# A change to a kernel

A Trainium2 kernel in raw Bass for eight cores. Each change is traced through the code before it is run; then its result is given, and at the end why.

## The inputs

The reference program's inputs, by name, type and shape, before any split over the cores:

~~~text
x: float32 [32, 64, 256]
ctx_2048: float32 [32, 64, 256]
L0_xattn_gamma: float32 [64]
L0_xattn_beta: float32 [64]
L0_xattn_Wq: float32 [512, 64]
L0_xattn_bq: float32 [512]
L0_xattn_Wkv: float32 [1024, 64]
L0_xattn_bkv: float32 [1024]
L0_xattn_Wo: float32 [64, 512]
L0_xattn_bo: float32 [64]
L1_xattn_ln1_w: float32 [256]
L1_xattn_ln1_b: float32 [256]
L1_xattn_ln2_w: float32 [256]
L1_xattn_ln2_b: float32 [256]
L1_xattn_maa_x: float32 [256]
L1_xattn_maa_w: float32 [256]
L1_xattn_maa_k: float32 [256]
L1_xattn_maa_v: float32 [256]
L1_xattn_maa_r: float32 [256]
L1_xattn_maa_g: float32 [256]
L1_xattn_maa_w1: float32 [256, 160]
L1_xattn_maa_w2: float32 [5, 32, 256]
L1_xattn_time_decay: float32 [256]
L1_xattn_decay_w1: float32 [256, 64]
L1_xattn_decay_w2: float32 [64, 256]
L1_xattn_faaaa: float32 [32, 8, 1]
L1_xattn_Wr: float32 [256, 256]
L1_xattn_Wk: float32 [256, 256]
L1_xattn_Wv: float32 [256, 256]
L1_xattn_Wg: float32 [256, 256]
L1_xattn_Wo: float32 [256, 256]
L1_xattn_gn_w: float32 [256]
L1_xattn_gn_b: float32 [256]
L1_xattn_fmaa_k: float32 [256]
L1_xattn_fmaa_r: float32 [256]
L1_xattn_fWk: float32 [256, 256]
L1_xattn_fWr: float32 [256, 256]
L1_xattn_fWv: float32 [256, 256]
~~~

## The kernel

This version passes the check below. Parts that the changes do not touch are left out, as marked.

~~~python
import numpy as np
import concourse.bass as bass
from concourse import mybir
from concourse.alu_op_type import AluOpType as ALU
from contextlib import ExitStack
from typing import Callable, NamedTuple
FP32 = mybir.dt.float32
FR = mybir.dt.float32r
BF16 = mybir.dt.bfloat16
ACT = mybir.ActivationFunctionType
CORES = 8
B_ALL, L, C = 32, 64, 256
B = B_ALL // CORES
P = 128
PAIRS = B // 2
CC = 64
HP = 4
H = 2 * HP
QT = C // P
UNITS = B * HP
T = B * L
TT = T // P
CT = C // P
HS = 8
MAA = 5
MD = 32
DD = 64
EPS = 1e-5
VECTORS = ["ln1_w", "ln1_b", "ln2_w", "ln2_b", "maa_x", "maa_w", "maa_k", "maa_v", "maa_r", "maa_g",
           "time_decay", "faaaa", "gn_w", "gn_b", "fmaa_k", "fmaa_r"]
SQUARES = ["Wr", "Wk", "Wv", "Wg", "Wo", "fWk", "fWr", "fWv"]
# ... lines 32 to 38 stand in the diff
    at, out = 0, {}
    for name, width in fields:
        out[name] = (at, width)
# ... lines 42 to 46 left out
def build(nc, dram):
    with ExitStack() as es:
        def sb(name, shape, dtype=FP32):
# ... lines 50 to 52 left out
        shared = Shared(nc, es, sb, sem)
        first = attention(nc, sb, sem, shared, dram)
        second = rwkv(nc, sb, sem, shared, dram)
# ... lines 56 to 82 left out
class Shared:
    def __init__(self, nc, es, sb, sem):
        self.psum = es.enter_context(nc.psum_tensor("psum", [P, 8 * 512], FP32))
        self.banks = [self.psum[:, b * 512:(b + 1) * 512] for b in range(8)]
        self.params = sb("params_sb", [P, WIDTH])
        self.X = sb("X", [P, PAIRS, C])
        self.ident = sb("ident", [P, P])
        self.eps = sb("eps", [P, 1])
# ... lines 91 to 93 left out
        self.norm1 = Norm(sb, sem, "time")
# ... lines 95 to 101 left out
        self.low_input = sem("low_input")
        self.low_product = sem("low_product")
    def par(self, name, *dims):
        at, width = OFF[name]
        v = self.params[:, at:at + width]
        return v.rearrange("p (a b) -> p a b", a=dims[0]) if dims else v
    def keep_clock(self, nc, bank, n):
        for _ in range(n):
            nc.tensor.matmul(bank[:, :], self.idle[:, 0:P], self.idle[:, :], start=True, stop=True)
class Norm:
    def __init__(self, sb, sem, name):
# ... lines 113 to 116 left out
        self.xa = sb("xa_" + name, [P, CT, B, L + 1])
# ... lines 118 to 123 left out
        self.turned = sem("turned_" + name)
        self.affine_done = sem("affine_done_" + name)
        self.state_in = sem("state_in_" + name)
        self.diff_done = sem("diff_done_" + name)
    def moments(self, nc, dve, X, j):
        nc.vector.bn_stats(self.stat[:, j, :], X[:, j, :]).then_inc(self.stats_done, 1)
        dve.wait_ge(self.stats_done, j + 1)
        nc.vector.bn_aggr(self.mom[:, j, :], self.stat[:, j, :]).then_inc(self.moments_done, 1)
    def inverse_std(self, nc, act, eps, j):
        act.wait_ge(self.moments_done, j + 1)
        nc.scalar.activation(self.rstd[:, j:j + 1], self.mom[:, j, 1:2], ACT.Ln, bias=eps[:, 0:1])\
            .then_inc(self.log_done, 1)
        act.wait_ge(self.log_done, j + 1)
        nc.scalar.activation(self.rstd[:, j:j + 1], self.rstd[:, j:j + 1], ACT.Exp, scale=-0.5)\
            .then_inc(self.rstd_done, 1)
    def normalise(self, nc, dve, X, j):
        dve.wait_ge(self.rstd_done, j + 1)
        nc.vector.tensor_scalar(self.xh[:, j, :], X[:, j, :], self.mom[:, j, 0:1], self.rstd[:, j:j + 1],
                                ALU.subtract, ALU.mult).then_inc(self.normalised, 1)
    def turn(self, nc, pe, banks, ident, tokens):
        for j in tokens:
            pe.wait_ge(self.normalised, j + 1)
            for c in range(CT):
                ins = nc.tensor.transpose(banks[c][:, j * P:(j + 1) * P], self.xh[:, j, c * P:(c + 1) * P],
                                          ident[:, :])
                if j == tokens[-1]:
                    ins.then_inc(self.turned, 1)
    def tokens_before(self, c, tokens):
        return by_sample(self.sx[:, c, :])[:, tokens, :], self.xa[:, c, tokens, 0:L], self.xa[:, c, tokens, 1:L + 1]
    def affine(self, nc, act, banks, weight, bias, samples, done=0):
        for c in range(CT):
            act.wait_ge(self.turned, done + c + 1)
            nc.scalar.activation(self.xa[:, c, samples, 1:L + 1], by_sample(banks[c][:, 0:T])[:, samples, :],
# ... lines 157 to 163 stand in the diff
def by_sample(t):
    return t.rearrange("p (b l) -> p b l", l=L)
PAIR_SAMPLES = [slice(0, 2), slice(2, 4)]
def low_inputs(nc, dve, shared, pair):
    N1 = shared.norm1
    samples, done = PAIR_SAMPLES[pair], CT * pair
    for c in range(CT):
        N1.diff(nc, dve, c, samples, done)
    for c in range(CT):
        dve.wait_ge(N1.diff_done, done + c + 1)
        difference, _, token = N1.tokens_before(c, samples)
        nc.vector.scalar_tensor_tensor(by_sample(shared.xx[:, c, :])[:, samples, :], difference,
                                       shared.par("maa_x")[:, c:c + 1], token, ALU.mult, ALU.add)\
            .then_inc(shared.low_input, 1)
def low_products(nc, pe, shared, pair, low_banks):
    maa_w1 = shared.par("maa_w1", CT)
    for bank, cols in zip(low_banks, (slice(0, P), slice(P, P + MD))):
        for ci in range(CT):
            pe.wait_ge(shared.low_input, CT * pair + ci + 1)
            ins = nc.tensor.matmul(bank, maa_w1[:, ci, cols], shared.xx[:, ci, pair * P:(pair + 1) * P],
                                   start=ci == 0, stop=ci == CT - 1)
        ins.then_inc(shared.low_product, 1)
def attention(nc, sb, sem, shared, dram):
    banks, X, ident, norm1 = shared.banks, shared.X, shared.ident, shared.norm1
# ... lines 188 to 195 left out
    HALF = [slice(0, CC), slice(CC, P)]
# ... lines 197 to 219 left out
    turned = banks[4:6]
# ... lines 221 to 229 left out
    def both_scores(g):
        first = shared.psum[:, 4 * (g % 2) * C:4 * (g % 2 + 1) * C]
# ... lines 232 to 266 left out
    probs_ready = sem("probs_ready")
# ... lines 268 to 289 left out
        for half in range(2):
# ... lines 291 to 299 left out
    def gpsimd(pool):
        pool.wait_ge(loaded0[2], 16)
        nc.gpsimd.tensor_copy(ident[:, :], par0("ident")).then_inc(ident_copied, 1)
        def normalise(g, h):
            s = g % 2
            pool.wait_ge(recip_ready, 2 * g + h + 1)
            for q in range(QT):
                n = 2 * h + q
                row = probs[:, g % PROBS, h, q, :]
                nc.gpsimd.tensor_scalar(row, row, recip[:, s, n:n + 1], 1.0, ALU.mult, ALU.mult)\
                    .then_inc(norm_ready, 1)
        for g in range(UNITS):
# ... lines 312 to 327 left out
            if g > UNITS // 2 and g % 2:
                per_unit = HS // (UNITS // 4)
                first = (g - UNITS // 2) // 2 * per_unit
# ... lines 331 to 333 left out
    def vector(dve):
# ... lines 335 to 372 left out
        def invert_sums(g, h):
            s, cols = g % 2, slice(2 * h, 2 * h + 2)
            dve.wait_ge(probs_ready, 4 * g + 2 * h + 2)
            nc.vector.reciprocal(recip[:, s, cols], sums[:, s, cols]).then_inc(recip_ready, 1)
        def take(kind, n):
            bank = product_banks(kind, n)
# ... lines 379 to 383 left out
            elif kind == "ln":
                dve.wait_ge(norm1.turned, CT)
                nc.vector.tensor_scalar(norm1.xa[:, 1, PAIR_SAMPLES[0], 1:L + 1], by_sample(bank[1][:, 0:P]),
                                        shared.par("ln1_w")[:, 1:2], shared.par("ln1_b")[:, 1:2], ALU.mult, ALU.add)\
                    .then_inc(norm1.affine_done, 1)
            else:
                dve.wait_ge(z_full, n + 1)
                nc.vector.tensor_copy(z[:, n, 1, :, :], by_head(bank[1])).then_inc(z_by_dve, 1)
        def take_pT(g):
# ... lines 393 to 395 left out
            nc.vector.tensor_copy(row_half(g, 1), blocks(turned[1])).then_inc(pT_by_dve, 1)
        def add_residual(m, part):
            i, s = divmod(m, 2)
            rows = HALF[s]
            if part == 0:
                dve.wait_ge(attended, HP * (m + 1))
                nc.vector.scalar_tensor_tensor(X[rows, i, :], acc[s][0:CC], out_bias[rows, 0:1], X[rows, i, :],
                                               ALU.add, ALU.add).then_inc(first_added, 1)
            else:
                dve.wait_ge(first_added, m + 1)
                nc.vector.tensor_tensor(X[rows, i, :], acc[s][CC:P], X[rows, i, :], ALU.add)\
                    .then_inc(residual_added, 1)
# ... lines 408 to 413 left out
        nc.vector.tensor_tensor(out_bias[:, :], par0("bo"), bias_out, ALU.add).then_inc(out_bias_ready, 1)
# ... lines 415 to 421 left out
        for g in range(UNITS):
# ... lines 423 to 425 left out
            if g in IN_SLOT:
                take(*IN_SLOT[g])
# ... lines 428 to 449 stand in the diff
            act.dma_start(p0[:, cols], dram["params0_dram"][:, cols]).then_inc(loaded0[part], 16)
        act.preload_act_table_set("natural_log_exp_and_others")
        act.wait_ge(eps_set, 1)
        act.wait_ge(gn_vars, 1)
        nc.scalar.activation(rstd[:, :], block_var, ACT.Ln, bias=shared.eps[:, 0:1]).then_inc(gn_log, 1)
        act.wait_ge(gn_log, 1)
        nc.scalar.activation(rstd[:, :], rstd[:, :], ACT.Exp, scale=-0.5).then_inc(gn_rstd, 1)
        act.wait_ge(qk_folded, 1)
        nc.scalar.activation(wqk[:, :, 0, :], qk_fold[0], ACT.Copy, scale=SCALE).then_inc(wqk_by_act, 1)
        act.wait_ge(qq_bias_ready, 2)
        def exps(g, h):
# ... lines 461 to 464 left out
            for q in range(QT):
                n = 2 * h + q
                nc.scalar.activation(probs[:, g % PROBS, h, q, :], scores(g, h)[:, q * C:(q + 1) * C], ACT.Exp,
                                     bias=neg_max[:, s, n:n + 1], accum_out=sums[:, s, n:n + 1])\
                    .then_inc(probs_ready, 1)
        def take(kind, n):
            bank = product_banks(kind, n)
# ... lines 472 to 476 left out
            elif kind == "ln":
                act.wait_ge(norm1.turned, CT)
                nc.scalar.activation(norm1.xa[:, 0, PAIR_SAMPLES[0], 1:L + 1], by_sample(bank[0][:, 0:P]),
                                     ACT.Identity, scale=shared.par("ln1_w")[:, 0:1],
                                     bias=shared.par("ln1_b")[:, 0:1]).then_inc(norm1.affine_done, 1)
            else:
                act.wait_ge(z_full, n + 1)
                nc.scalar.copy(z[:, n, 0, :, :], by_head(bank[0])).then_inc(z_by_act, 1)
        def take_pT(g):
# ... lines 486 to 488 left out
            nc.scalar.copy(row_half(g, 0), blocks(turned[0])).then_inc(pT_by_act, 1)
# ... lines 490 to 500 left out
        for g in range(UNITS):
# ... lines 502 to 504 left out
            if 0 < g < UNITS - 1:
                exps(g + 1, 0)
            if g in IN_SLOT:
                take(*IN_SLOT[g])
            if 0 < g < UNITS - 1:
# ... lines 510 to 517 stand in the diff
        pe.wait_ge(loaded0[0], 16)
        pe.wait_ge(stats_done, 2 * PAIRS)
        nc.tensor.matmul(block_mean, block, moments[:, :, 0], start=True, stop=True).then_inc(gn_means, 1)
        shared.keep_clock(nc, turned[1], 2)
        pe.wait_ge(loaded0[1], 16)
        for v in range(HP):
            for h, copy in HALF_PAIRS:
                ins = nc.tensor.matmul(qk_fold[h][HALF[copy], v, :], wq[HALF[h], v, :], wk[HALF[h], v, :],
                                       start=True, stop=True)
        ins.then_inc(qk_folded, 1)
        pe.wait_ge(gn_offsets, 3)
        nc.tensor.matmul(block_var, block, spread[:, :], start=True, stop=True).then_inc(gn_vars, 1)
        for v in range(HP):
            for rows in HALF:
                ins = nc.tensor.matmul(bias_fold[rows, v, :], wk[:, v, :], bq[:, v, :], start=True, stop=True)
        ins.then_inc(bias_folded, 1)
        shared.keep_clock(nc, turned[1], 6)
        def wait_taken(kind, n):
            if kind == "ln":
                pe.wait_ge(norm1.affine_done, CT)
# ... lines 538 to 540 left out
        def product(kind, n):
            bank = product_banks(kind, n)
            if kind == "qq":
# ... lines 544 to 548 left out
                for s in range(2):
                    ins = nc.tensor.matmul(bank[s][:, 0:C], wqk[HALF[s], v, :, :], xn[HALF[s], p, :],
                                           start=True, stop=True)
                ins.then_inc(qq_full, 1)
            elif kind == "ln":
                norm1.turn(nc, pe, bank, ident, [0])
            else:
# ... lines 556 to 558 left out
                for k in range(QT):
                    ins = nc.tensor.matmul(bank[k][:, :], cd[HALF[k], n, k * P:(k + 1) * P], wz[HALF[k], :, :, :],
                                           start=True, stop=True)
                ins.then_inc(z_full, 1)
        def score(g):
# ... lines 564 to 574 left out
            for q in range(QT):
                for h in range(2):
                    ins = nc.tensor.matmul(scores(g, h)[:, q * C:(q + 1) * C],
# ... lines 578 to 580 left out
        def turn(g):
            if g == 0:
                pe.wait_ge(ident_copied, 1)
                wait_taken("z", 0)
            else:
                pe.wait_ge(pT_by_act, g)
                pe.wait_ge(pT_by_dve, g)
            if g in IN_SLOT:
                wait_taken(*IN_SLOT[g])
            for h in range(2):
                pe.wait_ge(norm_ready, 4 * g + 2 * h + 2)
                for k in range(QT):
                    for q in range(QT):
                        for r, rows in enumerate(HALF):
                            ins = nc.tensor.transpose(blocks(turned[r])[:, (h * QT + k) * QT + q, :],
                                                      probs[rows, g % PROBS, h, q, k * P:(k + 1) * P],
                                                      ident[rows, rows])
            ins.then_inc(turned_ready, 1)
        def attend(g):
            m, v = divmod(g, HP)
            if g == 0:
                pe.wait_ge(qq_by_dve, HP)
            if v == 0:
                pe.wait_ge(z_by_act, m + 1)
                pe.wait_ge(z_by_dve, m + 1)
                if m > 1:
                    pe.wait_ge(residual_added, m - 1)
            pe.wait_ge(pT_by_act, g + 1)
            pe.wait_ge(pT_by_dve, g + 1)
            for k in range(QT):
                for h in range(2):
                    ins = nc.tensor.matmul(acc[m % 2][HALF[h]], z[:, m, k, 2 * v + h, :], pT[:, g % 2, h, k, :],
                                           start=v == 0 and k == 0, stop=v == HP - 1 and k == QT - 1,
                                           skip_group_check=True)
            ins.then_inc(attended, 1)
# ... lines 616 to 626 left out
        for v in range(HP):
            for h, copy in HALF_PAIRS:
                ins = nc.tensor.matmul(z_fold[h][HALF[copy], v, :], wv[HALF[h], v, :], wo[HALF[h], v, :],
                                       start=True, stop=True)
        ins.then_inc(z_folded, 1)
        score(1)
        pe.wait_ge(probs_ready, 4)
# ... lines 634 to 640 left out
        for g in range(UNITS):
            m, v = divmod(g, HP)
            if g + 2 < UNITS:
                score(g + 2)
            if g in IN_SLOT:
# ... lines 646 to 671 stand in the diff
    low1 = sb("low1", [P, T])
    low2 = sb("low2", [MD, T])
    xj = [sb(f"xj{j}", [P, CT, T]) for j in range(MAA)]
    dh = sb("dh", [DD, T])
    we = sb("we", [P, CT, T])
    r, k, v1, g, uk, own, yd, sq, rstd = (
        sb(n, [P, CT, T]) for n in ("r", "k", "v1", "g", "uk", "own", "yd", "sq", "group_rstd"))
    vhi, vlo = (sb(n, [P, CT, T], FR) for n in ("vhi", "vlo"))
# ... lines 680 to 682 left out
    s = sb("s", [P, RING, T])
    rs = sb("rs", [P, RING, T])
    spread_copy = sb("spread_copy", [P, 2, T])
# ... lines 686 to 692 stand in the diff
             "rs_by_pool", "rs_by_dve", "rs_summed", "squared", "group_var", "group_log", "group_rstd",
             "scaled", "gated", "output_product", "residual_added", "affine_by_dve",
             "key_input", "receptance_input", "key_product",
             "key_relu", "key_squared", "receptance_product", "receptance_tanh", "value_product", "value_gated",
             "output_ready", "stored"]
# ... lines 698 to 710 stand in the diff
    v_banks = [bank[2], bank[3]]
    var_bank = [banks[5][:, 0:T], banks[5][:, T:2 * T]]
    output_bank = [bank[2], bank[3]]
    key_bank, receptance_bank = [bank[4], bank[5]], [bank[0], bank[1]]
# ... lines 715 to 721 stand in the diff
    KV_BY_POOL = (3, 6, 9, 12)
    SPREADS = [0, 1, 3, 2, 4, 6, 5, 7, 9, 8, 10, 12, 11, 13, 14, 15]
    def spread_bank(n):
        return v_banks[SPREADS.index(n) % VRING]
    def kv_before(n):
        return sum(1 for m in range(n + 1) if m not in KV_BY_POOL)
    def wait_spread_taken(engine, n):
        if n in KV_BY_POOL:
            engine.wait_ge(S["spread_copied"], KV_BY_POOL.index(n) + 1)
        else:
            engine.wait_ge(S["kv_by_dve"], kv_before(n))
    def count(step, group):
        return sum(1 for n in range(step + 1) if (n in RS_BY_DVE) == group)
# ... lines 735 to 744 stand in the diff
        for b in range(TT):
            sp.wait_ge(S["output_ready"], sum(1 for piece in VALUES if piece[0] <= b))
# ... lines 747 to 756 stand in the diff
            pool.wait_ge(S["spread_copied"], at + 1)
            pool.wait_ge(S["k_taken"], c + 1)
            nc.gpsimd.tensor_tensor(a[:, n, :, 1:L], by_sample(spread_copy[:, at % 2, :])[:, :, 0:L - 1],
                                    by_sample(k[:, c, :])[:, :, 0:L - 1], ALU.mult).then_inc(S["kv_by_pool"], 1)
        for n, (c, t) in enumerate(STEPS):
# ... lines 762 to 770 left out
            nc.gpsimd.tensor_tensor(rs[:, n % RING, :], r[:, c, :], s[:, n % RING, :], ALU.mult)\
                .then_inc(S["rs_by_pool"], 1)
    def vector(dve):
        def mixed(dst, N, weight, c, done, samples):
            nc.vector.scalar_tensor_tensor(by_sample(dst[:, c, :])[:, samples, :],
                                           by_sample(N.sx[:, c, :])[:, samples, :],
# ... lines 777 to 810 stand in the diff
                .then_inc(S["v_low"], 1)
        def ruk(c):
            dve.wait_ge(S["r_taken"], c + 1)
            nc.vector.scalar_tensor_tensor(uk[:, c, :], k[:, c, :], vec["faaaa"][:, c:c + 1], r[:, c, :],
                                           ALU.mult, ALU.mult).then_inc(S["ruk_ready"], 1)
        def own_part(c):
            dve.wait_ge(S["ruk_summed"], c + 1)
            dve.wait_ge(S["v_taken"], c + 1)
            nc.vector.tensor_tensor(own[:, c, :], ruk_bank[c], v1[:, c, :], ALU.mult).then_inc(S["own_ready"], 1)
# ... lines 820 to 823 left out
        def place_decay(c):
            dve.wait_ge(S["decay_ready"], c + 1)
            dve.wait_ge(S["v_taken"], 1)
            nc.vector.tensor_copy(decay_in_psum[c], wd[:, c, :, :]).then_inc(S["decay_placed"], 1)
# ... lines 828 to 834 left out
        def step(n):
# ... lines 836 to 838 left out
            if n in KV_BY_POOL:
                dve.wait_ge(S["kv_by_pool"], KV_BY_POOL.index(n) + 1)
            else:
                dve.wait_ge(S["v_spread"], SPREADS.index(n) + 1)
                nc.vector.tensor_tensor(a[:, n, :, 1:L], by_sample(spread_bank(n))[:, :, 0:L - 1],
                                        by_sample(k[:, c, :])[:, :, 0:L - 1], ALU.mult).then_inc(S["kv_by_dve"], 1)
# ... lines 845 to 852 left out
            nc.vector.tensor_tensor_scan(s[:, n % RING, :], factors.rearrange("p b l -> p (b l)"),
                                         a[:, n, :, :].rearrange("p b l -> p (b l)"), 0.0,
                                         ALU.mult, ALU.add).then_inc(S["state_ready"], 1)
        def group_norm(c, part):
            if part == 0:
                dve.wait_ge(S["group_rstd"], c + 1)
                nc.vector.scalar_tensor_tensor(yd[:, c, :], y[c], shared.gn_half[:, 0, c:c + 1],
                                               rstd[:, c, :], ALU.mult, ALU.mult).then_inc(S["scaled"], 1)
            if part == 1:
                dve.wait_ge(S["scaled"], c + 1)
                dve.wait_ge(S["gate_ready"], c + 1)
# ... lines 864 to 871 stand in the diff
            if n in RS_BY_DVE:
                products_with_r(n)
            for between in BETWEEN.get(n, ()):
# ... lines 875 to 877 left out
        for c in range(CT):
            for part in range(2):
                group_norm(c, part)
# ... lines 881 to 891 left out
        dve.wait_ge(N2.turned, 2)
# ... lines 893 to 895 left out
        def difference(b):
            dve.wait_ge(N2.affine_done, 1 if b == 0 else 1 + CT)
# ... lines 898 to 900 left out
            samples = PAIR_SAMPLES[b]
# ... lines 902 to 914 left out
        for b in range(TT):
            dve.wait_ge(S["key_relu"], b + 1)
            nc.vector.tensor_tensor(kk[:, b, :], kk[:, b, :], kk[:, b, :], ALU.mult).then_inc(S["key_squared"], 1)
        def gate_value(n):
# ... lines 919 to 921 left out
            nc.vector.scalar_tensor_tensor(rr[:, b, cols], rr[:, b, cols], 1.0, bank_cols, ALU.add, ALU.mult)\
                .then_inc(S["value_gated"], 1)
        def add_value(n):
            b, cols, _ = VALUES[n]
            dve.wait_ge(S["value_gated"], n + 1)
            nc.vector.scalar_tensor_tensor(X[:, b, cols], rr[:, b, cols], 0.5, X[:, b, cols], ALU.mult, ALU.add)\
                .then_inc(S["output_ready"], 1)
        gate_value(0)
        add_value(0)
        for part in (gate_value, add_value):
# ... lines 932 to 943 stand in the diff
            act.wait_ge(S[name + "_product"], c + 1)
            if name == "v":
                act.wait_ge(S["v_low"], c + 1)
            nc.scalar.copy(to[:, c, :], bank[c]).then_inc(S[name + "_taken"], 1)
        def take_high_v(c):
            act.wait_ge(S["v_product"], c + 1)
            nc.scalar.copy(vhi[:, c, :], v_bank[c]).then_inc(S["v_high"], 1)
        def decay(c):
            act.wait_ge(S["decay_product"], c + 1)
            nc.scalar.activation(we[:, c, :], decay_bank[c], ACT.Exp, bias=vec["time_decay"][:, c:c + 1])\
# ... lines 954 to 957 left out
        def copy_spread(n):
            at = KV_BY_POOL.index(n)
            act.wait_ge(S["v_spread"], SPREADS.index(n) + 1)
# ... lines 961 to 963 left out
        def gate_tanh(c):
            act.wait_ge(S["gate_product"], c + 1)
            nc.scalar.activation(g[:, c, :], gate_bank[c], ACT.Tanh, scale=0.5).then_inc(S["gate_tanh"], 1)
# ... lines 967 to 982 left out
        for c in range(CT):
# ... lines 984 to 991 left out
            nc.scalar.activation(rstd[:, c, :], rstd[:, c, :], ACT.Exp, scale=-0.5).then_inc(S["group_rstd"], 1)
        def affine(b, c):
            act.wait_ge(N2.turned, CT * b + c + 1)
            nc.scalar.activation(N2.xa[:, c, PAIR_SAMPLES[b], 1:L + 1],
                                 by_sample(turn2[b][c][:, b * P:(b + 1) * P]), ACT.Identity,
                                 scale=vec["ln2_w"][:, c:c + 1], bias=vec["ln2_b"][:, c:c + 1])\
                .then_inc(N2.affine_done, 1)
# ... lines 999 to 1007 left out
        for b in range(TT):
            act.wait_ge(S["receptance_product"], b + 1)
            nc.scalar.activation(rr[:, b, :], receptance_bank[b], ACT.Tanh, scale=0.5)\
                .then_inc(S["receptance_tanh"], 1)
    def tensor(pe):
        def product(bank, w, src, cols):
            for ci in range(CT):
                ins = nc.tensor.matmul(bank, w[:, ci, cols], src[:, ci, :], start=ci == 0, stop=ci == CT - 1)
# ... lines 1016 to 1038 stand in the diff
            if (name, c) == ("v", 1):
                pe.wait_ge(S["decay_rate"], 1)
            if (name, c) == ("r", 1):
                pe.wait_ge(S["k_taken"], 2)
            to = {"k": k_bank, "v": v_bank, "r": r_bank}[name][c]
            product(to, W["W" + name], xj[SRC[name]], tile(c)).then_inc(S[name + "_product"], 1)
        def project_decay(c):
            if c == 0:
                pe.wait_ge(S["decay_tanh"], 1)
            else:
                pe.wait_ge(S["r_taken"], 1)
            nc.tensor.matmul(decay_bank[c], decay_w2[0:DD, tile(c)], dh[:, :], start=True, stop=True)\
                .then_inc(S["decay_product"], 1)
        def sum_ruk(c):
            pe.wait_ge(S["ruk_ready"], c + 1)
            if c == 0:
                pe.wait_ge(S["v_taken"], 2)
            else:
                pe.wait_ge(S["own_ready"], 1)
# ... lines 1058 to 1064 stand in the diff
            product(gate_bank[c], W["Wg"], xj[SRC["g"]], tile(c)).then_inc(S["gate_product"], 1)
        def spread_v(at):
# ... lines 1067 to 1073 stand in the diff
            nc.tensor.matmul(spread_bank(n), shared.spread[:, t, :], vhi[:, c, :], start=True, stop=False)
            nc.tensor.matmul(spread_bank(n), shared.spread[:, t, :], vlo[:, c, :], start=False, stop=True)\
                .then_inc(S["v_spread"], 1)
        def sum_rs(n):
# ... lines 1078 to 1084 stand in the diff
            pe.wait_ge(S["own_ready"], c + 1)
            nc.tensor.matmul(y[c], centre8, own[:, c, :], start=False, stop=False)
        def variance(c):
            pe.wait_ge(S["squared"], c + 1)
            if c == 0:
                pe.wait_ge(S["own_ready"], 2)
# ... lines 1091 to 1116 stand in the diff
        for n in range(NS):
            if n + VRING < NS:
                spread_v(n + VRING)
            for between in BETWEEN.get(n, ()):
# ... lines 1121 to 1128 left out
        def token_product(bank, src, w, done, ready):
            for ci in range(CT):
                pe.wait_ge(ready, ci + 1)
                for b in range(TT):
                    ins = nc.tensor.matmul(bank[b], src[:, ci, b * P:(b + 1) * P], w[:, ci, :],
                                           start=ci == 0, stop=ci == CT - 1)
                    if ci == CT - 1:
                        ins.then_inc(done, 1)
# ... lines 1137 to 1142 left out
        def key(b):
            for c in range(CT):
                for ci in range(CT):
                    if c == 0:
                        pe.wait_ge(S["key_input"], CT * b + ci + 1)
                    ins = nc.tensor.matmul(key_bank[b][:, tile(c)], W["fWk"][:, ci, tile(c)],
                                           fk[:, ci, b * P:(b + 1) * P], start=ci == 0, stop=ci == CT - 1)
            ins.then_inc(S["key_product"], 1)
        def receptance(b):
            pe.wait_ge(S["receptance_input"], CT * (b + 1))
            for ci in range(CT):
                ins = nc.tensor.matmul(receptance_bank[b], fr[:, ci, b * P:(b + 1) * P], W["fWr"][:, ci, :],
                                       start=ci == 0, stop=ci == CT - 1)
            ins.then_inc(S["receptance_product"], 1)
        def value(b, cols, bank_cols):
            pe.wait_ge(S["key_squared"], b + 1)
            for ci in range(CT):
                ins = nc.tensor.matmul(bank_cols, kk[:, b, tile(ci)], W["fWv"][:, ci, cols],
                                       start=ci == 0, stop=ci == CT - 1)
            ins.then_inc(S["value_product"], 1)
# ... lines 1163 to 1182 left out
def tiles(a):
    return a.reshape(-1, P, a.shape[1]).transpose(1, 0, 2).reshape(P, -1)
def pack0(inputs):
# ... lines 1186 to 1189 left out
    def by_head(w):
        pairs = w.reshape(HP, 2, CC, -1)
        full = np.zeros((HP, 2, CC, 2, w.shape[1]), w.dtype)
        for h in range(2):
            full[:, h, :, h] = pairs[:, h]
        return tiles(full.reshape(HP * P, -1))
    f = {"wq": tiles(l0("Wq")), "wk": tiles(l0("Wkv")[:HP * P]), "wv": tiles(l0("Wkv")[HP * P:]),
         "bq": by_head(l0("bq")[:, None]), "wo": tiles(np.ascontiguousarray(l0("Wo").T)),
         "bv": l0("bkv")[HP * P:].reshape(HP, P).T,
         "gamma": twice(l0("gamma")[:, None]), "beta": twice(l0("beta")[:, None]), "bo": twice(l0("bo")[:, None]),
         **constants0()}
    return np.ascontiguousarray(np.concatenate([f[name] for name, _ in FIELDS0], 1))
def pack(inputs):
    def l1(name):
        return np.asarray(inputs["L1_xattn_" + name])
    def padded(a):
# ... lines 1206 to 1217 stand in the diff
    for name in SQUARES:
        f[name] = tiles(l1(name).T)
    return np.ascontiguousarray(np.concatenate([f[name] for name, _ in FIELDS], 1))
def kernel(**inputs):
    import concourse.bacc as bacc
    from concourse.bass_utils import run_bass_kernel_spmd
    x = np.asarray(inputs["x"])
    context = np.asarray(inputs["ctx_2048"])
# ... lines 1226 to 1235 left out
    dram = {n: nc.dram_tensor(n, v.shape, FP32, kind="ExternalInput").ap() for n, v in in_maps[0].items()}
    dram["out_dram"] = nc.dram_tensor("out_dram", (PAIRS, P, C), FP32, kind="ExternalOutput").ap()
# ... lines 1238 to 1240 left out
~~~

## The check

Each version is built for the chip and then run in the instruction-level simulator with its race detector on. The run must end, and the outputs must be finite and agree with the reference within bounds. A version can fail by a data race, a semaphore race, a deadlock, NaN or inf, wrong values, a read of memory that it has not written, or a refusal by the build. The simulator fills memory that was never written with NaN and refuses most reads of bytes that still belong to an earlier tile. The race detector takes semaphore waits and drains, with what follows from them, as order. Queue order serves between TensorE's matmuls and transposes, except in the row-tile case below; on another engine it does not order a compute instruction's write after an earlier compute instruction's read, whatever the distance. It also counts as data races, when nothing orders them, two engines on one PSUM bank and 32-partition quadrant, reads included; two matmuls from different row tiles of one tiling mode into one bank and quadrant; and two Pool instructions in which different Q7 cores both read or both write the same 16 partitions, the cores being counted from each operand's start partition. A wait on an engine's compute instruction covers its earlier compute instructions. Most reads of SBUF or PSUM bytes last written under another tensor's name are refused, padding included.

## Change 1, to the kernel above

~~~diff
--- before.py
+++ after.py
@@ -32,7 +32,7 @@
 FIELDS0 = [("block", P), ("gamma", 1), ("beta", 1), ("wq", HP * CC), ("wk", HP * CC), ("bq", 2 * HP),
            ("wv", HP * CC), ("wo", HP * CC), ("bv", HP), ("bo", 1), ("ident", P)]
 FIELDS = [*[(n, CT) for n in VECTORS],
-          ("maa_w1", CT * MAA * MD), ("maa_w2", 4 * C), ("maa_w2g", C), ("decay_w1", CT * DD), ("decay_w2", C),
+          ("maa_w1", CT * MAA * MD), ("maa_w2", C), ("maa_w2g", C), ("decay_w1", CT * DD), ("decay_w2", C),
           *[(n, CT * C) for n in SQUARES],
           ("ones8", P), ("mean8", P), ("centre8", P), ("spread", HS * P), ("gather", HS * P)]
 def offsets(fields):
@@ -157,7 +157,7 @@
                                  ACT.Identity, scale=weight[:, c:c + 1], bias=bias[:, c:c + 1])\
                 .then_inc(self.affine_done, 1)
     def diff(self, nc, dve, c, samples, done=0):
-        dve.wait_ge(self.affine_done, done + (c + 1 if done else CT))
+        dve.wait_ge(self.affine_done, done + CT)
         dve.wait_ge(self.state_in, 1)
         difference, before, token = self.tokens_before(c, samples)
         nc.vector.tensor_tensor(difference, before, token, ALU.subtract).then_inc(self.diff_done, 1)
@@ -428,22 +428,25 @@
             if g + 2 < UNITS:
                 row_max(g + 2)
             if g + 1 < UNITS:
+                if g == UNITS - 2:
+                    low_inputs(nc, dve, shared, 0)
                 for h in range(2) if g > 0 else (1,):
                     invert_sums(g + 1, h)
-            if m > 0 and v in (1, 2):
+            if 0 < m < B - 1 and v in (1, 2):
                 add_residual(m - 1, v - 1)
+            if g == UNITS - 1:
+                for part in range(2):
+                    add_residual(B - 2, part)
             if m == B - 2 and v == 3:
                 dve.wait_ge(residual_added, 2)
                 norm1.moments(nc, dve, X, 0)
             if m == B - 1 and v == 0:
                 norm1.normalise(nc, dve, X, 0)
         take_pT(UNITS - 1)
-        low_inputs(nc, dve, shared, 0)
         for part in range(2):
             add_residual(B - 1, part)
         dve.wait_ge(residual_added, B)
         norm1.moments(nc, dve, X, 1)
-        norm1.normalise(nc, dve, X, 1)
     def scalar(act):
         for part in range(2):
             cols = slice(*PARTS0[part:part + 2])
@@ -510,8 +513,8 @@
                 exps(g + 1, 1)
             if m == B - 2 and v == 3:
                 norm1.inverse_std(nc, act, shared.eps, 0)
+        act.preload_act_table(ACT.Tanh)
         take_pT(UNITS - 1)
-        norm1.inverse_std(nc, act, shared.eps, 1)
     def tensor(pe):
         pe.wait_ge(idle_set, 1)
         shared.keep_clock(nc, turned[1], 10)
@@ -646,26 +649,29 @@
                 pe.wait_ge(pT_by_act, g)
                 pe.wait_ge(pT_by_dve, g)
                 product(*IN_SLOT[g])
-            if g > 0:
+            if g == UNITS - 1:
+                pe.wait_ge(probs_ready, 4 * UNITS)
+                low_products(nc, pe, shared, 0, low_banks_of(shared, 0))
+                turn(g)
                 attend(g - 1)
-            turn(g)
+            else:
+                if g > 0:
+                    attend(g - 1)
+                turn(g)
             if g == 0:
                 pe.wait_ge(probs_ready, 8)
                 shared.keep_clock(nc, banks[2], 3)
         attend(UNITS - 1)
-        low_products(nc, pe, shared, 0, low_banks_of(shared, 0))
-        shared.keep_clock(nc, banks[0], 7)
     return Layer(sync, gpsimd, vector, scalar, tensor)
 def low_banks_of(shared, pair):
-    if pair == 0:
-        return shared.banks[6][:, 0:P], shared.banks[6][0:MD, P:2 * P]
-    return shared.banks[4][:, 0:P], shared.banks[5][0:MD, 0:P]
+    bank = shared.banks[2 if pair == 0 else 7]
+    return bank[:, 0:P], bank[0:MD, P:2 * P]
 def rwkv(nc, sb, sem, shared, dram):
     par, banks, X, ident = shared.par, shared.banks, shared.X, shared.ident
     N1, N2, wd, a = shared.norm1, shared.norm2, shared.wd, shared.a
     ones8, mean8, centre8 = par("ones8"), par("mean8"), par("centre8")
     gather = par("gather", HS)
-    maa_w1, maa_w2, maa_w2g = par("maa_w1", CT), par("maa_w2", 4), par("maa_w2g")
+    maa_w1, maa_w2, maa_w2g = par("maa_w1", CT), par("maa_w2"), par("maa_w2g")
     decay_w1, decay_w2 = par("decay_w1", CT), par("decay_w2")
     W = {n: par(n, CT) for n in SQUARES}
     vec = {n: par(n) for n in VECTORS}
@@ -686,7 +692,8 @@
     fk, fr = (sb(n, [P, CT, T]) for n in ("fk", "fr"))
     kk = sb("kk", [P, TT, CT * P])
     rr = sb("rr", [P, TT, C])
-    names = ["low_tanh", "mix_product", "mix_difference", "mixed_by_dve", "mixed_by_pool",
+    names = ["low_tanh", "mix_product", "g_mix_product", "mix_difference", "w_mixed", "k_mixed", "v_mixed",
+             "r_mixed", "g_mixed",
              "decay_low", "decay_tanh", "decay_product", "decay_rate", "decay_ready", "k_product", "k_taken",
              "v_product", "v_taken", "v_high", "v_low", "r_product", "r_taken", "ruk_ready", "ruk_summed",
              "own_ready", "gate_product", "gate_tanh", "gate_ready", "v_spread", "kv_by_dve", "kv_by_pool", "spread_copied", "decay_placed", "state_ready",
@@ -698,13 +705,11 @@
     S = {n: sem("l1_" + n) for n in names}
     decay_low = banks[6][0:DD, 0:T]
     bank = [bank[:, 0:T] for bank in banks]
-    turn1 = y = [bank[0], bank[1]]
+    y = [bank[0], bank[1]]
+    turn1 = [bank[4], bank[5]]
     turn2 = [[bank[0], bank[1]], [bank[7], bank[6]]]
-    mix_banks = [[bank[2], bank[3]], [bank[0], bank[1]], [bank[2], bank[3]], [bank[0], bank[1]], [bank[0], bank[1]]]
-    MIX_BEFORE = {2: 0, 3: 1, 4: 3}
-    HALVES = [slice(0, P), slice(P, T)]
-    def mix_count(i, c=CT - 1, half=1):
-        return CT * i + c + 1 + (2 * CT if half else 0)
+    g_mix_bank = [bank[0], bank[1]]
+    PAIR_TOKENS = [slice(0, P), slice(P, T)]
     k_bank, v_bank, decay_bank, r_bank = [bank[7], bank[7]], [bank[4], bank[5]], [bank[5], bank[6]], [bank[6], bank[7]]
     ruk_bank, gate_bank = [bank[5], bank[5]], [bank[6], bank[7]]
     decay_in_psum = [by_sample(banks[4][:, c * T:(c + 1) * T]) for c in range(CT)]
@@ -715,7 +720,16 @@
     VALUES = [(0, slice(0, C), bank[2]), (1, slice(0, P), bank[3][:, 0:P]), (1, slice(P, C), bank[4][:, 0:P])]
     MIX = ("w", "k", "v", "r", "g")
     SRC = {"w": 0, "k": 1, "v": 2, "r": 3, "g": 4}
-    MIXED_BY_POOL = ("k", "r")
+    BY_PAIR = ("w", "v", "k")
+    DIFFERENCES = [*[(name, c, pair) for pair in range(PAIRS) for name in BY_PAIR for c in range(CT)],
+                   *[(name, c, None) for name in ("r", "g") for c in range(CT)]]
+    def mix_bank(name, c, pair):
+        if name == "g":
+            return g_mix_bank[c]
+        tokens = slice(0, T) if pair is None else PAIR_TOKENS[pair]
+        return banks[SRC[name]][:, c * T:(c + 1) * T][:, tokens]
+    def difference_count(name, pair, c=CT - 1):
+        return DIFFERENCES.index((name, c, pair)) + 1
     STEPS = [(c, t) for c in range(CT) for t in range(HS)]
     NS = len(STEPS)
     RS_BY_DVE = (NS - 1,)
@@ -735,10 +749,6 @@
     def wait_rs(engine, n):
         by_dve = n in RS_BY_DVE
         engine.wait_ge(S["rs_by_dve" if by_dve else "rs_by_pool"], count(n, by_dve))
-    def wait_mixed(engine, name):
-        by_pool = name in MIXED_BY_POOL
-        own = [m for m in MIX if (m in MIXED_BY_POOL) == by_pool]
-        engine.wait_ge(S["mixed_by_pool" if by_pool else "mixed_by_dve"], own.index(name) + 1)
     def tiles_by_sample(t):
         return t.rearrange("p c (b l) -> p c b l", b=B)
     def sync(sp):
@@ -747,10 +757,9 @@
             sp.dma_start(dram["out_dram"][b], X[:, b, :]).then_inc(S["stored"], 16)
         sp.wait_ge(S["stored"], 16 * TT)
     def gpsimd(pool):
-        for name in MIXED_BY_POOL:
-            pool.wait_ge(S["mix_difference"], mix_count(MIX.index(name)))
-            x = tiles_by_sample(xj[SRC[name]][:, :, :])
-            nc.gpsimd.tensor_tensor(x, x, N1.xa[:, :, :, 1:L + 1], ALU.add).then_inc(S["mixed_by_pool"], 1)
+        pool.wait_ge(S["mix_difference"], difference_count("r", None))
+        x = tiles_by_sample(xj[SRC["r"]][:, :, :])
+        nc.gpsimd.tensor_tensor(x, x, N1.xa[:, :, :, 1:L + 1], ALU.add).then_inc(S["r_mixed"], 1)
         def products_with_k(n):
             c = STEPS[n][0]
             at = KV_BY_POOL.index(n)
@@ -777,34 +786,39 @@
                                            vec[weight][:, c:c + 1], N.xa[:, c, samples, 1:L + 1],
                                            ALU.mult, ALU.add).then_inc(done, 1)
         dve.wait_ge(shared.constants_ready, 3 + HS)
-        for c in range(CT):
-            dve.wait_ge(N1.turned, CT + c + 1)
-            nc.vector.tensor_scalar(N1.xa[:, c, PAIR_SAMPLES[1], 1:L + 1], by_sample(turn1[c][:, P:T]),
-                                    vec["ln1_w"][:, c:c + 1], vec["ln1_b"][:, c:c + 1], ALU.mult, ALU.add)\
-                .then_inc(N1.affine_done, 1)
-        low_inputs(nc, dve, shared, 1)
-        def add_token(name):
-            dve.wait_ge(S["mix_difference"], mix_count(MIX.index(name)))
-            x = tiles_by_sample(xj[SRC[name]][:, :, :])
-            nc.vector.tensor_tensor(x, x, N1.xa[:, :, :, 1:L + 1], ALU.add).then_inc(S["mixed_by_dve"], 1)
-        def mix_difference(i, c, half=None):
-            name = MIX[i]
-            tokens = slice(0, T) if half is None else HALVES[half]
-            dve.wait_ge(S["mix_product"], mix_count(i, c, 0 if half == 0 else 1))
-            nc.vector.scalar_tensor_tensor(xj[SRC[name]][:, c, tokens], mix_banks[i][c][:, tokens],
+        def add_token(name, pair):
+            dve.wait_ge(S["mix_difference"], difference_count(name, pair))
+            tokens, samples = (slice(0, T), slice(0, B)) if pair is None else (PAIR_TOKENS[pair], PAIR_SAMPLES[pair])
+            x = xj[SRC[name]][:, :, tokens].rearrange("p c (b l) -> p c b l", l=L)
+            nc.vector.tensor_tensor(x, x, N1.xa[:, :, samples, 1:L + 1], ALU.add).then_inc(S[name + "_mixed"], 1)
+        def mix_difference(name, c, pair):
+            tokens = slice(0, T) if pair is None else PAIR_TOKENS[pair]
+            if name == "g":
+                dve.wait_ge(S["g_mix_product"], c + 1)
+            else:
+                dve.wait_ge(S["mix_product"], PAIRS if pair is None else pair + 1)
+            nc.vector.scalar_tensor_tensor(xj[SRC[name]][:, c, tokens], mix_bank(name, c, pair),
                                            vec["maa_" + name][:, c:c + 1], N1.sx[:, c, tokens],
                                            ALU.add, ALU.mult).then_inc(S["mix_difference"], 1)
-        def mix_in(i, half=None):
+        for c in range(CT):
+            mix_difference("w", c, 0)
+        N1.normalise(nc, dve, X, 1)
+        add_token("w", 0)
+        mix_difference("v", 0, 0)
+        dve.wait_ge(N1.turned, CT + 1)
+        nc.vector.tensor_scalar(N1.xa[:, 0, PAIR_SAMPLES[1], 1:L + 1], by_sample(turn1[0][:, P:T]),
+                                vec["ln1_w"][:, 0:1], vec["ln1_b"][:, 0:1], ALU.mult, ALU.add)\
+            .then_inc(N1.affine_done, 1)
+        low_inputs(nc, dve, shared, 1)
+        mix_difference("v", 1, 0)
+        add_token("v", 0)
+        for c in range(CT):
+            mix_difference("k", c, 0)
+        add_token("k", 0)
+        for name in BY_PAIR:
             for c in range(CT):
-                mix_difference(i, c, half)
-            if MIX[i] not in MIXED_BY_POOL and half != 0:
-                add_token(MIX[i])
-        for i in range(2):
-            mix_in(i, 0)
-        for i in range(2):
-            mix_in(i, 1)
-        for i in range(2, MAA - 1):
-            mix_in(i)
+                mix_difference(name, c, 1)
+            add_token(name, 1)
         def v_low(c):
             dve.wait_ge(S["v_high"], c + 1)
             nc.vector.tensor_tensor(vlo[:, c, :], v_bank[c], vhi[:, c, :].bitcast(FP32), ALU.subtract)\
@@ -864,8 +878,10 @@
                 nc.vector.scalar_tensor_tensor(yd[:, c, :], yd[:, c, :], shared.gn_half[:, 1, c:c + 1],
                                                g[:, c, :], ALU.add, ALU.mult).then_inc(S["gated"], 1)
         v_low(0)
-        BETWEEN = {0: [lambda: place_decay(0)], 1: [lambda: mix_difference(MAA - 1, 0)], 2: [lambda: mix_difference(MAA - 1, 1)],
-                   3: [lambda: ruk(0)], 4: [lambda: v_low(1)], 5: [lambda: add_token("g")],
+        for c in range(CT):
+            mix_difference("r", c, None)
+        BETWEEN = {0: [lambda: place_decay(0)], 1: [lambda: mix_difference("g", 0, None)], 2: [lambda: mix_difference("g", 1, None)],
+                   3: [lambda: ruk(0)], 4: [lambda: v_low(1)], 5: [lambda: add_token("g", None)],
                    6: [lambda: place_decay(1)], 7: [lambda: ruk(1)], 8: [lambda: own_part(0)], 13: [lambda: own_part(1)]}
         for n in range(NS):
             step(n)
@@ -932,12 +948,19 @@
             for n in range(1, len(VALUES)):
                 part(n)
     def scalar(act):
+        def low_tanh(pair):
+            for n, (low, bank) in enumerate(zip((low1, low2), low_banks_of(shared, pair))):
+                act.wait_ge(shared.low_product, 2 * pair + n + 1)
+                nc.scalar.activation(low[:, pair * P:(pair + 1) * P], bank, ACT.Tanh).then_inc(S["low_tanh"], 1)
+        low_tanh(0)
+        act.preload_act_table_set("natural_log_exp_and_others")
+        N1.inverse_std(nc, act, shared.eps, 1)
+        act.wait_ge(N1.turned, 2 * CT)
+        nc.scalar.activation(N1.xa[:, 1, PAIR_SAMPLES[1], 1:L + 1], by_sample(turn1[1][:, P:T]), ACT.Identity,
+                             scale=vec["ln1_w"][:, 1:2], bias=vec["ln1_b"][:, 1:2]).then_inc(N1.affine_done, 1)
         act.preload_act_table(ACT.Tanh)
-        for pair in range(PAIRS):
-            for n, (low, bank) in enumerate(zip((low1, low2), low_banks_of(shared, pair))):
-                act.wait_ge(shared.low_product, 2 if pair == 0 else 2 + n + 1)
-                nc.scalar.activation(low[:, pair * P:(pair + 1) * P], bank, ACT.Tanh).then_inc(S["low_tanh"], 1)
-        act.wait_ge(S["decay_low"], 1)
+        low_tanh(1)
+        act.wait_ge(S["decay_low"], PAIRS)
         nc.scalar.activation(dh[:, :], decay_low, ACT.Tanh).then_inc(S["decay_tanh"], 1)
         def take(name, c):
             to, bank = {"k": (k, k_bank), "r": (r, r_bank), "v": (v1, v_bank)}[name]
@@ -1016,23 +1039,46 @@
             return ins
         def tile(c):
             return slice(c * P, (c + 1) * P)
-        N1.turn(nc, pe, turn1, ident, [1])
-        def mix(i, half=None):
-            j = SRC[MIX[i]]
-            tokens = slice(0, T) if half is None else HALVES[half]
-            w, src = (maa_w2g[0:MD], low2) if j == 4 else (maa_w2[:, j], low1)
-            pe.wait_ge(S["low_tanh"], 1 if half == 0 else 4 if j == 4 else 3)
+        def mix(pair):
+            pe.wait_ge(S["low_tanh"], 2 if pair == 0 else 3)
+            if pair > 0:
+                pe.wait_ge(S["mix_difference"], difference_count("k", pair - 1))
             for c in range(CT):
-                if half == 1:
-                    pe.wait_ge(S["mix_difference"], mix_count(i, c, 0))
-                if i in MIX_BEFORE:
-                    pe.wait_ge(S["mix_difference"], mix_count(MIX_BEFORE[i], c))
-                nc.tensor.matmul(mix_banks[i][c][:, tokens], w[:, tile(c)], src[:, tokens],
-                                 start=True, stop=True).then_inc(S["mix_product"], 1)
+                for name in MIX[:4]:
+                    j = SRC[name]
+                    rows = slice(j * MD, (j + 1) * MD)
+                    ins = nc.tensor.matmul(mix_bank(name, c, pair), maa_w2[rows, tile(c)],
+                                           low1[rows, PAIR_TOKENS[pair]], start=True, stop=True)
+            ins.then_inc(S["mix_product"], 1)
+        def mix_g():
+            pe.wait_ge(S["low_tanh"], 2 * PAIRS)
+            pe.wait_ge(S["mix_difference"], difference_count("k", 1))
+            for c in range(CT):
+                nc.tensor.matmul(g_mix_bank[c], maa_w2g[0:MD, tile(c)], low2[:, :], start=True, stop=True)\
+                    .then_inc(S["g_mix_product"], 1)
+        def project_low_decay(pair):
+            pe.wait_ge(S["w_mixed"], pair + 1)
+            tokens = PAIR_TOKENS[pair]
+            for ci in range(CT):
+                ins = nc.tensor.matmul(decay_low[:, tokens], decay_w1[:, ci, :], xj[SRC["w"]][:, ci, tokens],
+                                       start=ci == 0, stop=ci == CT - 1)
+            ins.then_inc(S["decay_low"], 1)
+        def project_v(pair):
+            pe.wait_ge(S["v_mixed"], pair + 1)
+            if pair == 0:
+                pe.wait_ge(N1.affine_done, 2 * CT)
+            tokens = PAIR_TOKENS[pair]
+            for ci in range(CT):
+                ins = nc.tensor.matmul(v_bank[0][:, tokens], W["Wv"][:, ci, tile(0)], xj[SRC["v"]][:, ci, tokens],
+                                       start=ci == 0, stop=ci == CT - 1)
+            if pair == 1:
+                ins.then_inc(S["v_product"], 1)
         def project(name, c):
-            if c == 0:
-                wait_mixed(pe, name)
-            if name in ("k", "v") and c == 0:
+            if (name, c) == ("k", 0):
+                pe.wait_ge(S["k_mixed"], PAIRS)
+            if (name, c) == ("r", 0):
+                pe.wait_ge(S["r_mixed"], 1)
+            if (name, c) == ("k", 0):
                 pe.wait_ge(S["low_tanh"], 2 * PAIRS)
             if (name, c) == ("k", 1):
                 pe.wait_ge(S["k_taken"], 1)
@@ -1058,7 +1104,7 @@
             nc.tensor.matmul(ruk_bank[c], ones8, uk[:, c, :], start=True, stop=True).then_inc(S["ruk_summed"], 1)
         def project_gate(c):
             if c == 0:
-                wait_mixed(pe, "g")
+                pe.wait_ge(S["g_mixed"], 1)
                 pe.wait_ge(S["decay_rate"], 2)
             else:
                 pe.wait_ge(S["r_taken"], 2)
@@ -1067,7 +1113,7 @@
             n = SPREADS[at]
             c, t = STEPS[n]
             if at == 0:
-                pe.wait_ge(S["mix_difference"], mix_count(2))
+                pe.wait_ge(S["mix_difference"], difference_count("r", None))
             if at >= VRING:
                 wait_spread_taken(pe, SPREADS[at - VRING])
             pe.wait_ge(S["v_low"], c + 1)
@@ -1078,7 +1124,7 @@
             c, t = STEPS[n]
             wait_rs(pe, n)
             if n == 0:
-                pe.wait_ge(S["mix_difference"], mix_count(MAA - 1))
+                pe.wait_ge(S["mix_difference"], difference_count("g", None))
             nc.tensor.matmul(y[c], gather[:, t, :], rs[:, n % RING, :], start=t == 0, stop=t == HS - 1)\
                 .then_inc(S["rs_summed"], 1)
         def add_own(c):
@@ -1091,26 +1137,21 @@
             else:
                 pe.wait_ge(S["group_log"], 1)
             nc.tensor.matmul(var_bank[c], mean8, sq[:, c, :], start=True, stop=True).then_inc(S["group_var"], 1)
-        mix(0, 0)
+        mix(0)
+        shared.keep_clock(nc, banks[5], 9)
+        N1.turn(nc, pe, turn1, ident, [1])
+        project_low_decay(0)
         low_products(nc, pe, shared, 1, low_banks_of(shared, 1))
-        pe.wait_ge(N1.affine_done, 2 * CT)
-        mix(1, 0)
-        mix(0, 1)
-        mix(1, 1)
-        mix(2)
-        wait_mixed(pe, "w")
-        for ci in range(CT):
-            ins = nc.tensor.matmul(decay_low, decay_w1[:, ci, :], xj[SRC["w"]][:, ci, :],
-                                   start=ci == 0, stop=ci == CT - 1)
-        ins.then_inc(S["decay_low"], 1)
-        mix(3)
-        project("v", 0)
+        project_v(0)
+        mix(1)
+        project_low_decay(1)
+        project_v(1)
+        project_decay(0)
         project("k", 0)
-        project_decay(0)
         for n in range(VRING):
             spread_v(n)
         project("r", 0)
-        mix(4)
+        mix_g()
         BETWEEN = {0: [lambda: project("k", 1)], 2: [lambda: project("v", 1)], 3: [lambda: project_decay(1)],
                    4: [lambda: project("r", 1)], 6: [lambda: sum_ruk(0)],
                    7: [lambda: project_gate(0)], 10: [lambda: sum_ruk(1), lambda: add_own(0)], 11: [lambda: project_gate(1)]}
@@ -1206,12 +1247,7 @@
         full = np.zeros((P, a.shape[1]), a.dtype)
         full[:a.shape[0]] = a
         return full
-    def rows_alone(a):
-        full = np.zeros((len(a), MD, len(a), C), a.dtype)
-        for j, rows in enumerate(a):
-            full[j, :, j] = rows
-        return full.reshape(P, -1)
-    f = {"maa_w1": tiles(l1("maa_w1")), "maa_w2": rows_alone(l1("maa_w2")[:4]), "maa_w2g": padded(l1("maa_w2")[4]),
+    f = {"maa_w1": tiles(l1("maa_w1")), "maa_w2": l1("maa_w2")[:4].reshape(P, C), "maa_w2g": padded(l1("maa_w2")[4]),
          "decay_w1": tiles(l1("decay_w1")), "decay_w2": padded(l1("decay_w2")), **constants()}
     for name in VECTORS:
         f[name] = l1(name).reshape(CT, P).T
~~~

### Trace

1. The diff, hunk by hunk.
- FIELDS: "maa_w2" shrinks from 4*C to C columns.
- `diff`: waits `affine_done` at `done + CT`.
- Attention DVE: `low_inputs` pair 0 moves to g=14, residual 2 to g=15, and `normalise` 1 leaves.
- Attention ACT: `inverse_std` 1 leaves; a Tanh preload enters.
- Attention PE: at g=15, `low_products` pair 0 comes before `turn` and `attend(14)`.
- `low_banks_of`: both products of a pair share one bank, bank 2 or bank 7.
- rwkv names and banks: `turn1` in 4 and 5, mix banks 0 to 3, per-token `*_mixed` semaphores, `DIFFERENCES`.
- Pool: only r is mixed there.
- DVE: new order of differences, `normalise` 1, one affine.
- BETWEEN: r and g differences.
- ACT: `low_tanh(pair)`, `inverse_std` 1, one affine, `decay_low` at 2.
- PE: `mix(pair)` over four row tiles, `mix_g`, decay and v projections per pair, new call order.
- `pack`: maa_w2 becomes `reshape(P, C)`.

2. Weights. `rows = slice(j * MD, (j + 1) * MD)` gives 0:32, 32:64, 64:96 and 96:128. `l1("maa_w2")[:4].reshape(P, C)` puts matrix j on exactly those rows, and low1 uses the same rows. Both operands start in the same partitions. The field is C=256 wide and the packed array is 256 wide. The shapes agree.

3. Do different row tiles meet in one bank? `mix_bank` takes `banks[SRC[name]]`: w to 0, k to 1, v to 2, r to 3. For c=1, pair=1 the columns are 384:512, inside one bank. Each row tile keeps its own bank. `mix_g` uses rows 0:32 into banks 0 and 1, and bank 1 was written from rows 32:64. It waits `difference_count("k", 1)`, the index of ("k", 1, 1) plus one = 12. That DVE instruction followed `mix_product` 2, so the writes are ordered by semaphore. This closes.

4. Is the count order the issue order? The list gives w0 w1 v0 v1 k0 k1 for pair 0 (1 to 6), the same for pair 1 (7 to 12), r 13 and 14, g 15 and 16. DVE issues w, w, v0, (affine, `low_inputs`), v1, k, k, then pair 1, then r, then g from BETWEEN. They match. `mix(1)` waits 6, so the w, k and v banks are free. Bank 3 holds r pair 0 unread, but `mix(1)` writes other columns, and start clears bits, not data, as the Trainium skill's PSUM page states.

5. Attention end. UNITS=16. `low_inputs` at g=14 needs `affine_done` 2, and IN_SLOT is left out, so the slot of "ln" cannot be checked. `normalise` 0 is at g=12, so a slot of 13 or 14 would serve. Residual 2 at g=15 waits `attended` 12, which `attend(11)` reaches. `attend(12)` waits `residual_added` 2, reached at g=10. No cycle shows in the printed lines.

6. Is bank 2 free for `low_products` pair 0? Odd g uses columns 1024:2048, banks 2 and 3. `pe.wait_ge(probs_ready, 4 * UNITS)` = 64 covers the last exp of g=15. `turn(15)` then waits for probabilities whose recip follows `low_inputs` on DVE. The chain runs forward.

7. Pair 0 readers. `low_products` increments `low_product` once per bank: after the first group (columns 0:128, partitions 0:128) it reads 1, after the second (columns 128:256, partitions 0:32) it reads 2. `low_tanh(0)` with n=0 waits only 1. Could ACT read bank 2 while PE writes the second group? ACT first runs `take_pT(UNITS - 1)`, which copies what `turn(15)` wrote. The exact wait is in left-out lines, but the copy of `turned[0]` must follow `turned_ready` of g=15, which PE issues after both low products. A wait on a PE instruction covers its earlier ones. On that reading pair 0 is ordered.

8. The same question for pair 1. `low_banks_of(shared, 1)` is bank 7: [:, 0:128] and [0:32, 128:256]. Formerly pair 1 had banks 4 and 5, and the wait of `2 + n + 1` was per bank; pair 0, which did share a bank, waited 2 for both. Now PE runs `low_products(nc, pe, shared, 1, ...)`: the first group takes `low_input` 3 and 4, then increments `low_product` to 3. The second group's waits on 3 and 4 are already met, so its two matmuls go at once into bank 7, quadrant 0. ACT in `low_tanh(1)`, n=0 executes `act.wait_ge(shared.low_product, 3)` and reads bank 7, partitions 0:128, quadrant 0 among them.

9. Does another edge delay that ACT read past the second group? Before it ACT waits `rstd`'s own log, `N1.turned` 4, and runs the affine and a preload. `turned` 4 comes from `N1.turn`, which PE issues before `low_products` 1. No ACT wait names anything after the first group. In the other direction, the second group waits on nothing from ACT beyond what `low_input` 4 brings, which is the ACT affine, earlier than the tanh. So read and write are unordered: TensorE write against ScalarE read in bank 7, quadrant 0. The PSUM page says such a pair collides even at disjoint columns. This is a fault on the printed lines.

10. Bank 7 otherwise: `project("k", 0)` waits `low_tanh` 4, and `low_input` 3 follows DVE's last residual read. Neither adds a conflict.

11. Banks 4 and 5. `keep_clock(nc, banks[5], 9)` follows `mix(0)`, and `attend(15)` waited for both pT copies, so bank 5 is free. DVE reads bank 4 after `turned` 3 while PE transposes into bank 5: different banks. `project_v(0)` into bank 4 waits `affine_done` 4, and `project_decay(0)` into bank 5 comes later. Ordered.

12. Bank 6. `project_low_decay(0)` waits `w_mixed` 1, after residual 2 on DVE; pair 1 uses columns 128:256 as a finished, separate group. ACT reads it after `decay_low` 2. Nothing is wrong here.

13. Spreads and deadlock. `spread_v` at 0 waits 14, issued by DVE after `v_low(0)`, which needs `v_product` 1 from `project_v(1)`, ahead of the spreads on PE. `y` in banks 0 and 1 waits 16. `normalise` 1 waits `rstd_done` 2; ACT gives it after `low_tanh(0)`, with no dependence on DVE's later work. No cycle.

14. Weighing. The one fault followed to its end is step 8: the second low product of pair 1 shares bank 7 and quadrant 0 with a tanh read released one increment too early. It is missing an order on every schedule, so the race detector should report it before wrong values could be compared. The unseen "ln" slot is the remaining doubt. The forecast is a data race by PSUM bank conflict.

Verdict before the run: it fails with a data race (chance of passing: 5 in 100).

### Result

The version failed with a data race.

~~~text
PsumBankConflict: PSUM bank conflict (core 0): Activation READ(psum) and the earlier PE WRITE(psum) both use PSUM bank 7, partitions 0-31, and nothing orders them: the earlier instruction is PE instruction #513 and engine Activation is only synchronized with PE instructions through #511.
Prior Instruction I-1753 :  PE Matmult wait:S[low_input]>=4 out=[dt.float32@psum_set+3712:[[4096, 32], [1, 128]]] in=[dt.float32@xx_set+384:[[512, 128], [1, 128]], dt.float32@params_sb_set+320:[[7776, 128], [1, 32]]] start_tensor_calc=False stop_tensor_calc=True tile_size=(128, 32) tile_position=(0, 0)  update:S[low_product]++1
Current Instruction I-944 : ACT Activation wait:S[low_product]>=3 out=[dt.float32@low1_set+128:[[256, 128], [1, 128]]] in=[dt.float32@psum_set+3584:[[4096, 128], [1, 128]], 0, 1, 0] func=ActivationFunctionType.Tanh  update:S[l1_low_tanh]++1
~~~

## Trying a fix

Step 8 found it: PE #513, the second pair 1 product, writes bank 7 at +3712 and raises `low_product` to 4, while `low_tanh(1)` reads +3584 after count 3, reached at #511. Waiting for `2 * pair + 2` covers both products in either pair's shared bank.

~~~diff
--- before.py
+++ after.py
@@ -951,5 +951,5 @@
         def low_tanh(pair):
             for n, (low, bank) in enumerate(zip((low1, low2), low_banks_of(shared, pair))):
-                act.wait_ge(shared.low_product, 2 * pair + n + 1)
+                act.wait_ge(shared.low_product, 2 * pair + 2)
                 nc.scalar.activation(low[:, pair * P:(pair + 1) * P], bank, ACT.Tanh).then_inc(S["low_tanh"], 1)
         low_tanh(0)
~~~

Both tanh reads of a pair now follow both of its products, at counts 2 and 4. The second product needs only `low_input` 2 or 4, which no tanh of the same pair feeds, so the later wait closes no cycle. `mix(0)` and `project("k", 0)` still wait for the tanhs before reusing banks 2 and 7. The doubt left is a second fault that this race hid, such as one in left-out attention lines or the per-pair order. Chance of passing: 83 in 100.

The patched version passed the check.

The run confirms that the longer wait closes the reported pair and that the patched version has no other fault that the check finds; it was not run on a chip. It cures the fault: the overlap that it takes from pair 1, of the first tanh with the second product, is the conflict itself. Separate banks in `low_banks_of` are another place to mend. The longer wait for pair 0 was not tested alone.

## Why change 1 failed

The rule is per bank and 32-partition quadrant, from the check's text and the PSUM page, so disjoint columns do not help. Before the change pair 1 had banks 4 and 5, and pair 0, which shared bank 6, waited for 2.

A chip would be harmed when the accesses overlap: the PSUM page reports error 1004 and wrong data for a ScalarE read against a TensorE write. Not run on a chip here.

The trace in hindsight. Steps 8 and 9 decided it, and they hold.

One slip, in step 1: "BETWEEN: r and g differences". The r differences stand in a loop before `BETWEEN`; its changed entries hold g's two differences, as step 4 has it, and `add_token("g", None)`. The same step calls the `*_mixed` semaphores per-token; there is one for each of the mixes w, k, v, r and g.

Steps 5 and 6 rest partly on left-out lines (`IN_SLOT`, `scores`), steps 10 and 12 on the unseen placement of `acc`, and step 7 on the unseen wait in `take_pT`. The patched version keeps the "ln" slot and the attention order, so its pass closes the doubt of step 5 for the simulator. It makes pair 0 wait for 2 as well, so it does not test step 7.

To carry over. When matmul outputs that were in separate PSUM banks are moved into one, recheck every reader's wait: a count per product releases another engine while PE may still write the same bank and quadrant, disjoint columns or not.
